# A change to a kernel

A Trainium2 kernel in raw Bass. Each change is traced through the code before it is run; then its result is given, and at the end why.

## The inputs

From the reference program:

~~~python
kernel_name = 'mk_conv_attn_hybrid_d2_conv_nchw96_8a6215'
~~~

The reference program's inputs, by name, type and shape:

~~~text
x: float32 [16, 96, 64, 64]
L0_conv_in_proj_w: float32 [384, 96]
L0_conv_conv2d_w: float32 [192, 1, 3, 3]
L0_conv_m_in_proj_w: float32 [384, 192]
L0_conv_m_conv1d_w: float32 [192, 1, 3]
L0_conv_m_conv1d_b: float32 [192]
L0_conv_m_x_proj_w: float32 [44, 192]
L0_conv_m_dt_proj_w: float32 [192, 12]
L0_conv_m_dt_proj_b: float32 [192]
L0_conv_m_A_log: float32 [192, 16]
L0_conv_m_D: float32 [192]
L0_conv_m_out_proj_w: float32 [192, 192]
L0_conv_out_proj_w: float32 [96, 192]
L1_attn_w1: float32 [192, 96]
L1_attn_bn1_gamma: float32 [192]
L1_attn_bn1_beta: float32 [192]
L1_attn_bn1_mean: float32 [192]
L1_attn_bn1_var: float32 [192]
L1_attn_r: float32 [192, 192]
L1_attn_i: float32 [192, 192]
L1_attn_rb: float32 [192]
L1_attn_ib: float32 [192]
L1_attn_w2: float32 [96, 192]
L1_attn_bn2_gamma: float32 [96]
L1_attn_bn2_beta: float32 [96]
L1_attn_bn2_mean: float32 [96]
L1_attn_bn2_var: float32 [96]
L1_ffn_W1: float32 [384, 96]
L1_ffn_b1: float32 [384]
L1_ffn_W2: float32 [96, 384]
L1_ffn_b2: float32 [96]
~~~

## The kernel

This version passes the check below. Parts that the changes do not touch are left out, as marked.

~~~python
import concourse.bass as bass
from concourse import mybir
from contextlib import ExitStack
F32 = mybir.dt.float32
BF16 = mybir.dt.bfloat16
F16 = mybir.dt.float16
F8 = mybir.dt.float8e5
ALU = mybir.AluOpType
ACT = mybir.ActivationFunctionType
B, C, H, W = 16, 96, 64, 64
L = H * W
DI = 2 * C
NS = 16
G = B // 2
TC = 512
NCH = L // TC
# ... lines 17 to 19 left out
NF = 64
# ... lines 21 to 24 left out
        self.sem, self.names = sem, names.split()
    def after(self, run, name):
        return run * len(self.names) + (self.names.index(name) + 1)
def wait(eng, sem, value):
    if isinstance(value, int) and value <= 0:
        return
    eng.wait_ge(sem, value)
def stand_apart(eng, passed):
    eng.sem_inc(passed, 1)
# ... lines 34 to 38 left out
        def sb(name, shape, dt=F32):
            return ctx.enter_context(nc.sbuf_tensor(name, shape, dt))
# ... lines 41 to 49 left out
        eps = sb("gn_eps", [C, 1])
        gmat = sb("gn_gmat", [C, C])
        ps_m = ctx.enter_context(nc.psum_tensor("gn_ps_m", [C, 512], F32))
        ps_v = ctx.enter_context(nc.psum_tensor("gn_ps_v", [C, 512], F32))
        s_const = ctx.enter_context(nc.semaphore("gn_const"))
        s_zero = ctx.enter_context(nc.semaphore("gn_zero"))
        passed = ctx.enter_context(nc.semaphore("gn_passed"))
# ... lines 57 to 63 left out
        xv = x.rearrange("(g b) c l -> g b c l", b=2)
# ... lines 65 to 129 left out
def scan_stage(nc, xn, w, delta):
    with ExitStack() as ctx:
        def sb(name, shape, dt=F32):
            return ctx.enter_context(nc.sbuf_tensor(name, shape, dt))
        def sem(name):
            return ctx.enter_context(nc.semaphore(name))
# ... lines 136 to 170 left out
        ot = sb("ot", [C, 2, TC])
        ps_b = ctx.enter_context(nc.psum_tensor("ps_b", [128, 2, TC], F32))
        ps_c = ctx.enter_context(nc.psum_tensor("ps_c", [128, 2, TC], F32))
        ps_y = ctx.enter_context(nc.psum_tensor("ps_y", [128, 2, TC], F32))
# ... lines 175 to 178 left out
        passed = sem("passed")
# ... lines 180 to 207 left out
        stored = sem("stored")
# ... lines 209 to 244 left out
        with nc.Block() as block:
# ... lines 246 to 271 left out
                def mm(out, lhsT, rhs, start, stop):
                    return nc.tensor.matmul(out, lhsT, rhs, start=start, stop=stop)
# ... lines 274 to 490 left out
            def _(dve):
# ... lines 492 to 495 left out
                def body(r, par, t, k, conv, pre, S, post):
                    i1, q, nx = r + 1, r - 1, 1 - par
                    for s in range(UN):
                        U = r * UN + s
                        if pre and s == 0:
                            at = keep_v[:, i1 // 2, i1 % 2, :] if isinstance(i1, int) else keep_v[:, t - 1 + k, 1 - k, :]
# ... lines 502 to 506 left out
                        if S:
# ... lines 508 to 513 left out
                            wait(dve, da_ready, U + 1)
                            wait(dve, p_ready, U - 1)
                            wait(dve, u_ready, U + 1)
                            wait(dve, hst_kept, U - (UN - 1))
                            for j in range(2):
                                ins = nc.vector.tensor_tensor_scan(
                                    h[:, s % 2, j, :], da[:, s % 2, j, :], u[:, s % 2, j, :],
                                    hst[:, 2 * s + j:2 * s + j + 1], ALU.mult, ALU.add)
                            ins.then_inc(h_ready, 1)
                            if s >= 1 and pre:
# ... lines 524 to 530 stand in the diff
                                nc.vector.scalar_tensor_tensor(
                                    xs[:, pv, tile, :], xs[:, pv, tile, :], cols[:, tile, 4:5],
                                    ps_y[:, (3 * pv + tile) % 2, :], ALU.mult, ALU.add).then_inc(y_out, 1)
                        if post:
                            for n in {4: (0,), 5: (1, 2)}.get(s, ()):
                                wait_step(dve, PEQ, q, f"mo{n}")
                                nc.vector.tensor_tensor(gs[:, nx, n, :], (bank_b, bank_a, bank_b)[n], gs[:, nx, n, :],
                                                        ALU.mult).then_inc(DVQ.sem, 1)
# ... lines 539 to 573 left out
            def _(pool):
# ... lines 575 to 577 left out
                def body(r, par, t, k, conv, pre, S, post):
                    i1, q, nx = r + 1, r - 1, 1 - par
                    for s in range(UN):
                        U = r * UN + s
                        if S:
                            wait(pool, h_ready, U + 1)
                            wait(pool, c_copied, U + 1)
                            wait(pool, ps_ready, U)
                            tt(p[:, :, :], h[:, s % 2, :, :], cc[:, s % 2, :, :], ALU.mult).then_inc(p_ready, 1)
# ... lines 587 to 593 stand in the diff
                                wait_step(pool, AC, rr, f"zs{tile}")
                                tt(zs[:, pv, tile, :], xs[:, pv, tile, :], zs[:, pv, tile, :], ALU.mult)\
                                    .then_inc(yz_ready, 1)
                        if pre:
# ... lines 598 to 607 left out
                            if s in L_AT:
# ... lines 609 to 611 left out
                                tt(lg[:, n, :], lg[:, n, :], dtx[:, nx, n, :], ALU.add).then_inc(PO.sem, 1)
                            if s in D_AT:
                                n = D_AT.index(s)
                                wait_step(pool, PO, i1, f"l{n}")
                                tt(dt_[:, nx, n, :], dt_[:, nx, n, :], lg[:, n, :], ALU.add).then_inc(PO.sem, 1)
                all_runs(pool, body)
def load_consts(sp, sem, pairs):
# ... lines 619 to 625 stand in the diff
        def sem(name):
            return ctx.enter_context(nc.semaphore(name))
        def pb(name, shape):
# ... lines 629 to 640 stand in the diff
        w1 = sb("b1_w1", [C + 1, DI])
        bn = sb("b1_bn", [C + 1, 4, DI])
        eps = sb("b1_eps", [C + 1, 1])
        ps_c = pb("b1_ps_c", [C, 2, TC])
        ps_v = pb("b1_ps_v", [C, 2, TC])
        ps_h = pb("b1_ps_h", [128, 2, TC])
# ... lines 647 to 653 stand in the diff
        copied, normed, fcopied = sem("b1_copied"), sem("b1_normed"), sem("b1_fcopied")
        block = ctx.enter_context(nc.Block())
        xv = x.rearrange("(g b) c l -> g b c l", b=2)
        dv = delta.rearrange("(g k) b c n -> g b c k n", k=NCH)
        @block.sync
        def _(sp):
# ... lines 660 to 691 stand in the diff
            nc.vector.reciprocal(bn[:, 3, :], bn[:, 3, :]).then_inc(s_set, 1)
            dve.wait_ge(s_set, 4)
            nc.vector.tensor_tensor(bn[:, 0, :], bn[:, 0, :], bn[:, 3, :], ALU.mult).then_inc(s_set, 1)
            dve.wait_ge(s_set, 5)
            nc.vector.tensor_tensor(w1[0:C, :], w1[0:C, :], bn[0:C, 0, :], ALU.mult).then_inc(s_set, 1)
# ... lines 697 to 795 stand in the diff
    NE = 33
    with ExitStack() as ctx:
        def sb(name, shape, dt=F32):
            return ctx.enter_context(nc.sbuf_tensor(name, shape, dt))
        def sem(name):
            return ctx.enter_context(nc.semaphore(name))
        at = sb("b2_at", [128, 4, K8, N2])
# ... lines 803 to 811 left out
        Z = sb("b2_z", [128, 2, N2])
        ps_r = ctx.enter_context(nc.psum_tensor("b2_ps_r", [128, 2, TC], F32))
        ps_i = ctx.enter_context(nc.psum_tensor("b2_ps_i", [128, 2, TC], F32))
        ps_d = ctx.enter_context(nc.psum_tensor("b2_ps_d", [128, 2, TC], F32))
        s_w = sem("b2_w_in")
        loaded = [sem(f"b2_loaded{q}") for q in range(4)]
        stored = [sem(f"b2_stored{q}") for q in range(4)]
# ... lines 819 to 917 left out
        def _(pool):
            pool.wait_ge(s_w, 144)
            c3 = coef[:, 2, :, :].rearrange("p b c -> p (b c)")
            with pool.Fori(0, G) as g:
                for e in range(NE):
                    n = g * NE + e
                    pool.wait_ge(u_done, n + 1)
                    nc.gpsimd.tensor_tensor(U[:, e % 2, :], U[:, e % 2, :], c3, ALU.add).then_inc(biased, 1)
                    pool.wait_ge(biased, n + 1)
                    pool.wait_ge(v_done, n + 1)
# ... lines 928 to 934 stand in the diff
        def sem(name):
            return ctx.enter_context(nc.semaphore(name))
        def pb(name, shape):
            return ctx.enter_context(nc.psum_tensor(name, shape, F32))
# ... lines 939 to 956 stand in the diff
        w2 = sb("b3_w2", [C, 2, C])
        bn = sb("b3_bn", [C, 4])
        wf1 = sb("b3_wf1", [C, 4 * C])
        wf2 = sb("b3_wf2", [128, 3, C])
        bf1 = sb("b3_bf1", [128, 3])
        bf2 = sb("b3_bf2", [C, 1])
        wq1 = sb("b3_wq1", [C, 4 * C], F8)
        wq2 = sb("b3_wq2", [128, 3, C], F8)
        bq1 = sb("b3_bq1", [128, 3], F8)
        bq2 = sb("b3_bq2", [C, 1], F8)
        eps = sb("b3_eps", [C, 1])
        ps_y = pb("b3_ps_y", [C, 2, TC])
        ps_o = pb("b3_ps_o", [C, TC])
        ps_c = pb("b3_ps_c", [C, TC])
        ps_v = pb("b3_ps_v", [C, TC])
        ps_f = pb("b3_ps_f", [128, 2, TC])
        ps_g = pb("b3_ps_g", [C, TC])
        s_w, s_set, s_setv = sem("b3_w_in"), sem("b3_set"), sem("b3_setv")
        dd_in = [sem(f"b3_dd_in{b}") for b in range(2)]
        xt_in = [sem(f"b3_xt_in{b}") for b in range(2)]
        dl_in, stored = sem("b3_dl_in"), sem("b3_stored")
        passed = sem("b3_passed")
        added, finished = sem("b3_added"), sem("b3_finished")
        inversed, mixed, centred, varred, up, down = (sem("b3_pe_" + n) for n in
                                                      ("inversed", "mixed", "centred", "varred", "up", "down"))
        y0, scaled, squared, logged, exped, up16, down16 = (sem("b3_act_" + n) for n in
                                                            ("y0", "scaled", "squared", "logged", "exped", "up16",
                                                             "down16"))
        y1, summed, copied, quant, relued, cast8, o_done = (sem("b3_dve_" + n) for n in
                                                            ("y1", "summed", "copied", "quant", "relued", "cast8",
                                                             "o"))
        block = ctx.enter_context(nc.Block())
# ... lines 989 to 995 stand in the diff
                (cen[:, :], w["centre"]), (avg[:, :], w["average"]), (fi[:, :], w["idft1"]),
# ... lines 997 to 1070 stand in the diff
            dve.wait_ge(s_set, 2)
            nc.vector.reciprocal(bn[:, 3:4], bn[:, 3:4]).then_inc(s_setv, 1)
            nc.vector.tensor_copy(wq1[:, :], wf1[:, :], saturate=False)
            nc.vector.tensor_copy(wq2[:, :, :], wf2[:, :, :], saturate=False)
            nc.vector.tensor_copy(bq1[:, :], bf1[:, :], saturate=False)
            nc.vector.tensor_copy(bq2[:, :], bf2[:, :], saturate=False).then_inc(s_setv, 1)
            dve.wait_ge(s_setv, 2)
            nc.vector.tensor_tensor(bn[:, 0:1], bn[:, 0:1], bn[:, 3:4], ALU.mult).then_inc(s_setv, 1)
            nc.vector.tensor_copy(bf1[:, :], bq1[:, :])
            nc.vector.tensor_copy(bf2[:, :], bq2[:, :]).then_inc(s_setv, 1)
            dve.wait_ge(s_setv, 4)
# ... lines 1082 to 1182 stand in the diff
    spec = nc.dram_tensor("spectrum", (G, 2, 32, NF, 2, DI), F32, kind="Internal").ap()
    back = nc.dram_tensor("spectrum_back", (G, 2, NF, 32, 2, DI), F32, kind="Internal").ap()
    group_norm_stage(nc, w["x"], w["group_mean"], xn)
    scan_stage(nc, xn, w, delta)
    spectrum_in_stage(nc, w["x"], delta, w, spec)
    spectrum_mix_stage(nc, spec, w, back)
    output_stage(nc, w["x"], delta, back, w, out)
# ... lines 1190 to 1201 left out
        for part in range(3):
# ... lines 1203 to 1215 left out
    n2 = np.arange(NF)[:, None]
# ... lines 1217 to 1321 left out
~~~

## The check

Each version is built for the chip and then run in the instruction-level simulator with its race detector on. The run must end, and the outputs must be finite and agree with the reference within bounds. A version can fail by a data race, a semaphore race, a deadlock, NaN or inf, wrong values, a read of memory that it has not written, or a refusal by the build. The simulator fills memory that was never written with NaN and refuses most reads of bytes that still belong to an earlier tile.

## Change 1, to the kernel above

~~~diff
--- before.py
+++ after.py
@@ -524,7 +524,7 @@
                                 keep_states(U - 1, s - 1, par)
                         if s == 0 and S and not (isinstance(r, int) and r == 0):
                             keep_states(U - 1, UN - 1, 1 - par)
-                        for tile, at, mine in ((0, 10, S), (1, 18, S), (2, 2, post)):
+                        for tile, at, mine in ((0, 10, S), (1, 18, S), (2, 1, post)):
                             if s == at and mine:
                                 rr, pv = (r, par) if tile < 2 else (r - 1, 1 - par)
                                 wait(dve, y_summed, rr * UN + 8 * (tile + 1))
@@ -587,7 +587,7 @@
                             wait(pool, p_ready, U + 1)
                             wait(pool, y_summed, U - 1)
                             tt(ps[:, s % 2, :], p[:, 0, :], p[:, 1, :], ALU.add).then_inc(ps_ready, 1)
-                        for tile, at, mine in ((0, 10, S), (1, 18, S), (2, 2, post)):
+                        for tile, at, mine in ((0, 10, S), (1, 18, S), (2, 1, post)):
                             if s == at and mine:
                                 rr, pv = (r, par) if tile < 2 else (r - 1, 1 - par)
                                 wait(pool, y_out, rr * 3 + (tile + 1))
@@ -619,7 +619,21 @@
     for tile, src in pairs:
         sp.dma_start(tile, src).then_inc(sem, 16)
     return 16 * len(pairs)
+def chunk_steps(eng, step, steps_after):
+    for i in range(2 * NCH):
+        step(0, i)
+    with eng.Fori(1, G - 1) as g:
+        for i in range(2 * NCH):
+            step(g, i)
+    for i in range(2 * NCH + steps_after):
+        step(G - 1, i)
+def chunk_behind(g, i, lag):
+    k = i - lag
+    if isinstance(g, int) and not 0 <= g * 2 * NCH + k < B * NCH:
+        return None
+    return g * (2 * NCH) + k, k % (2 * NCH), g * 2 + k // NCH
 def spectrum_in_stage(nc, x, delta, w, spec):
+    NJ = NF // NCH
     with ExitStack() as ctx:
         def sb(name, shape, dt=F32):
             return ctx.enter_context(nc.sbuf_tensor(name, shape, dt))
@@ -629,12 +643,13 @@
             return ctx.enter_context(nc.psum_tensor(name, shape, F32))
         xt = sb("b1_xt", [C, 2, L])
         dl = sb("b1_dl", [C, 2, NCH, TC])
-        tn = sb("b1_tn", [C, L])
-        tp = sb("b1_tp", [C + 1, NF, NF])
-        lv = sb("b1_lv", [C, L])
+        ts = sb("b1_sum", [C, 2, TC])
+        tn = sb("b1_tn", [C, 4, TC])
+        lv = sb("b1_lv", [C, 4, TC])
+        tp = sb("b1_tp", [C + 1, 2, TC])
         sq = sb("b1_sq", [C, 2, TC])
-        h0 = sb("b1_h0", [128, NF // 2, DI])
-        fa = sb("b1_fa", [128, NF // 2, DI])
+        h0 = sb("b1_h0", [128, 2, 2, 2, DI])
+        fa = sb("b1_fa", [128, 2, NF // 2, DI])
         cen = sb("b1_cen", [C, C])
         avg = sb("b1_avg", [C, C])
         f1 = sb("b1_f1", [128, 128])
@@ -647,7 +662,7 @@
         ps_f = pb("b1_ps_f", [128, 2, TC])
         s_w, s_set = sem("b1_w_in"), sem("b1_set")
         loaded = [sem(f"b1_loaded{b}") for b in range(2)]
-        stored = sem("b1_stored")
+        stored = [sem(f"b1_stored{b}") for b in range(2)]
         added = sem("b1_added")
         squared, logged, exped, relued = sem("b1_squared"), sem("b1_logged"), sem("b1_exped"), sem("b1_relued")
         centred, varred, hid, four = sem("b1_centred"), sem("b1_varred"), sem("b1_hid"), sem("b1_four")
@@ -660,32 +675,45 @@
             load_consts(sp, s_w, [(cen[:, :], w["centre"]), (avg[:, :], w["average"]), (f1[:, :], w["dft1"]),
                                   (w1[0:C, :], w["w1"]),
                                   (bn[:, :, :], w["bn1"].to_broadcast([C + 1, 4, DI]))])
-            with sp.Fori(0, G) as g:
+            def load(g, b):
+                wait(sp, added, (g * 2 + (b - 1)) * NCH)
+                sp.dma_start(xt[:, b, :], xv[g, b]).then_inc(loaded[b], 16)
+                sp.dma_start(dl[:, b, :, :], dv[g, b]).then_inc(loaded[b], 16)
+            def store(g, b):
+                sp.wait_ge(fcopied, (g * 2 + b) * (2 * NCH) + 2 * NCH)
+                for par in range(2):
+                    for ri in range(2):
+                        p0 = 64 * par + 32 * ri
+                        sp.dma_start(spec[g, ri, :, par::2, b, :], fa[p0:p0 + 32, b, :, :]).then_inc(stored[b], 16)
+            load(0, 0)
+            load(0, 1)
+            with sp.Fori(1, G) as g:
                 for b in range(2):
-                    r = g * 2 + b
-                    sp.wait_ge(centred, g * (2 * NCH))
-                    if b:
-                        sp.wait_ge(centred, g * (2 * NCH))
-                    sp.dma_start(xt[:, b, :], xv[g, b]).then_inc(loaded[b], 16)
-                    sp.dma_start(dl[:, b, :, :], dv[g, b]).then_inc(loaded[b], 16)
-                for b in range(2):
-                    r = g * 2 + b
-                    sp.wait_ge(fcopied, r * 12 + 12)
-                    for par in range(2):
-                        for ri in range(2):
-                            p0 = 64 * par + 32 * ri
-                            sp.dma_start(spec[g, ri, :, par::2, b, :], fa[p0:p0 + 32, :, :]).then_inc(stored, 16)
-            sp.wait_ge(stored, B * 64)
+                    load(g, b)
+                    store(g - 1, b)
+            store(G - 1, 0)
+            store(G - 1, 1)
+            for b in range(2):
+                sp.wait_ge(stored[b], G * 64)
         @block.gpsimd
         def _(pool):
             nc.gpsimd.memset(eps[:, :], BN_EPS).then_inc(s_set, 1)
             pool.wait_ge(s_set, 1)
             nc.gpsimd.memset(tp[C:C + 1, :, :], 1.0).then_inc(s_set, 1)
-            with pool.Fori(0, G) as g:
-                for b in range(2):
-                    pool.wait_ge(loaded[b], g * 32 + 32)
-                    nc.gpsimd.tensor_tensor(xt[:, b, :], xt[:, b, :], dl[:, b, :, :].rearrange("c k n -> c (k n)"),
-                                            ALU.add).then_inc(added, 1)
+            def step(g, i):
+                at = chunk_behind(g, i, 0)
+                if at:
+                    c, k, r = at
+                    b, j = k // NCH, k % NCH
+                    if j == 0:
+                        pool.wait_ge(loaded[b], g * 32 + 32)
+                    wait(pool, centred, c - 1)
+                    tokens = xt[:, b, :].rearrange("c (n1 n2) -> c n2 n1", n2=NF)[:, NJ * j:NJ * (j + 1), :]
+                    change = dl[:, b, :, :].rearrange("c k n -> c (k n)")\
+                        .rearrange("c (n1 n2) -> c n2 n1", n2=NF)[:, NJ * j:NJ * (j + 1), :]
+                    nc.gpsimd.tensor_tensor(ts[:, k % 2, :].rearrange("c (a n) -> c a n", a=NJ), tokens, change, ALU.add)\
+                      .then_inc(added, 1)
+            chunk_steps(pool, step, 0)
         @block.vector
         def _(dve):
             dve.wait_ge(s_set, 3)
@@ -697,99 +725,101 @@
             nc.vector.tensor_tensor(bn[:, 2, :], bn[:, 2, :], bn[:, 0, :], ALU.mult).then_inc(s_set, 1)
             dve.wait_ge(s_set, 7)
             nc.vector.tensor_tensor(w1[C:C + 1, :], bn[C:C + 1, 1, :], bn[C:C + 1, 2, :], ALU.subtract).then_inc(s_set, 1)
-            with dve.Fori(0, G) as g:
-                for b in range(2):
-                    r = g * 2 + b
-                    dve.wait_ge(hid, r * 16)
-                    for k in range(NCH):
-                        dve.wait_ge(centred, r * NCH + (k + 1))
-                        nc.vector.tensor_copy(tn[0:C, k * TC:(k + 1) * TC], ps_c[:, k % 2, :]).then_inc(copied, 1)
-                    dve.wait_ge(exped, r + 1)
-                    dve.wait_ge(copied, r * NCH + NCH)
-                    nc.vector.tensor_tensor(tp[0:C, :, :].rearrange("p b a -> p a b"),
-                                            tn[:, :].rearrange("p (a b) -> p a b", a=NF),
-                                            lv[:, :].rearrange("p (a b) -> p a b", a=NF), ALU.mult).then_inc(normed, 1)
-                    dve.wait_ge(stored, r * 64)
-                    for m in range(12):
-                        dve.wait_ge(four, r * 12 + (m + 1))
-                        nc.vector.tensor_copy(fa[:, :, :].rearrange("p j c -> p (j c)")[:, m * TC:(m + 1) * TC],
-                                              ps_f[:, m % 2, :]).then_inc(fcopied, 1)
+            def step(g, i):
+                at = chunk_behind(g, i, 4)
+                if at:
+                    c, k, r = at
+                    wait(dve, exped, c + (2 - k % 2))
+                    wait(dve, copied, c + 1)
+                    wait(dve, hid, (c - 1) * 2)
+                    nc.vector.tensor_tensor(tp[0:C, k % 2, :], tn[:, k % 4, :], lv[:, k % 4, :], ALU.mult)\
+                      .then_inc(normed, 1)
+                at = chunk_behind(g, i, 1)
+                if at:
+                    c, k, r = at
+                    wait(dve, centred, c + 1)
+                    nc.vector.tensor_copy(tn[:, k % 4, :], ps_c[:, k % 2, :]).then_inc(copied, 1)
+                at = chunk_behind(g, i, 6)
+                if at:
+                    c, k, r = at
+                    b, j = k // NCH, k % NCH
+                    if j == 0:
+                        wait(dve, stored[b], (r - b) * 32)
+                    for hf in range(2):
+                        wait(dve, four, c * 2 + (hf + 1))
+                        nc.vector.tensor_copy(fa[:, b, 4 * j + 2 * hf:4 * j + 2 * hf + 2, :],
+                                              ps_f[:, hf, 0:2 * DI].rearrange("p (a c) -> p a c", a=2)).then_inc(fcopied, 1)
+            chunk_steps(dve, step, 6)
         @block.scalar
         def _(act):
             act.wait_ge(s_w, 5 * 16)
             act.wait_ge(s_set, 2)
             nc.scalar.activation(bn[:, 3, :], bn[:, 3, :], ACT.Sqrt, bias=eps[:, :]).then_inc(s_set, 1)
-            with act.Fori(0, G) as g:
-                for b in range(2):
-                    r = g * 2 + b
-                    act.wait_ge(normed, r)
-                    for k in range(NCH + 1):
-                        if k < NCH:
-                            act.wait_ge(copied, r * NCH + (k + 1))
-                            if k >= 2:
-                                act.wait_ge(varred, r * NCH + (k - 1))
-                            else:
-                                act.wait_ge(varred, r * NCH)
-                            nc.scalar.activation(sq[:, k % 2, :], tn[:, k * TC:(k + 1) * TC], ACT.Square).then_inc(squared, 1)
-                        if k >= 1:
-                            act.wait_ge(varred, r * NCH + k)
-                            nc.scalar.activation(lv[:, (k - 1) * TC:k * TC], ps_v[:, (k - 1) % 2, :], ACT.Ln,
-                                                 bias=eps[0:C, :]).then_inc(logged, 1)
-                    act.wait_ge(logged, r * NCH + NCH)
-                    nc.scalar.activation(lv[:, :], lv[:, :], ACT.Exp, scale=-0.5).then_inc(exped, 1)
-                    act.wait_ge(four, r * 12)
-                    for j in range(16):
-                        act.wait_ge(hid, r * 16 + (j + 1))
-                        nc.scalar.activation(h0[:, 2 * j:2 * j + 2, :],
-                                             ps_h[:, j % 2, 0:2 * DI].rearrange("p (a c) -> p a c", a=2), ACT.Relu)\
+            def step(g, i):
+                at = chunk_behind(g, i, 2)
+                if at:
+                    c, k, r = at
+                    wait(act, copied, c + 1)
+                    wait(act, varred, c - 1)
+                    nc.scalar.activation(sq[:, k % 2, :], tn[:, k % 4, :], ACT.Square).then_inc(squared, 1)
+                at = chunk_behind(g, i, 5)
+                if at:
+                    c, k, r = at
+                    wait(act, four, (c - 1) * 2)
+                    for hf in range(2):
+                        wait(act, hid, c * 2 + (hf + 1))
+                        nc.scalar.activation(h0[:, k % 2, hf, :, :],
+                                             ps_h[:, hf, 0:2 * DI].rearrange("p (a c) -> p a c", a=2), ACT.Relu)\
                           .then_inc(relued, 1)
+                at = chunk_behind(g, i, 2)
+                if at:
+                    c, k, r = at
+                    wait(act, varred, c + 1)
+                    wait(act, normed, c - 3)
+                    nc.scalar.activation(lv[:, k % 4, :], ps_v[:, k % 2, :], ACT.Ln, bias=eps[0:C, :]).then_inc(logged, 1)
+                    if k % 2 == 1:
+                        wait(act, logged, c + 1)
+                        pair = lv[:, k % 4 - 1:k % 4 + 1, :]
+                        nc.scalar.activation(pair, pair, ACT.Exp, scale=-0.5).then_inc(exped, 2)
+            chunk_steps(act, step, 5)
         @block.tensor
         def _(pe):
             pe.wait_ge(s_w, 5 * 16)
             pe.wait_ge(s_set, 8)
-            with pe.Fori(0, G) as g:
-                for b in range(2):
-                    r = g * 2 + b
-                    pe.wait_ge(added, r + 1)
-                    for k in range(NCH + 1):
-                        if k < NCH:
-                            n = r * NCH + (k - 1) if k >= 1 else None
-                            if k >= 2:
-                                pe.wait_ge(copied, r * NCH + (k - 1))
-                                pe.wait_ge(squared, r * NCH + (k - 1))
-                            else:
-                                pe.wait_ge(copied, r * NCH)
-                                pe.wait_ge(squared, r * NCH)
-                            nc.tensor.matmul(ps_c[:, k % 2, :], cen[:, :], xt[:, b, k * TC:(k + 1) * TC],
-                                             start=True, stop=True).then_inc(centred, 1)
-                        if k >= 1:
-                            pe.wait_ge(squared, r * NCH + k)
-                            if k >= 3:
-                                pe.wait_ge(logged, r * NCH + (k - 2))
-                            else:
-                                pe.wait_ge(logged, r * NCH)
-                            nc.tensor.matmul(ps_v[:, (k - 1) % 2, :], avg[:, :], sq[:, (k - 1) % 2, :],
-                                             start=True, stop=True).then_inc(varred, 1)
-                    pe.wait_ge(normed, r + 1)
-                    for j in range(16):
-                        if j >= 2:
-                            pe.wait_ge(relued, r * 16 + (j - 1))
-                        else:
-                            pe.wait_ge(relued, r * 16)
+            def mm(out_, lhsT, rhs):
+                return nc.tensor.matmul(out_, lhsT, rhs, start=True, stop=True)
+            def step(g, i):
+                at = chunk_behind(g, i, 1)
+                if at:
+                    c, k, r = at
+                    wait(pe, added, c + 1)
+                    wait(pe, copied, c - 1)
+                    mm(ps_c[:, k % 2, :], cen[:, :], ts[:, k % 2, :]).then_inc(centred, 1)
+                at = chunk_behind(g, i, 5)
+                if at:
+                    c, k, r = at
+                    wait(pe, normed, c + 1)
+                    for hf in range(2):
+                        wait(pe, relued, c * 2 + (hf - 1))
                         for a in range(2):
-                            n2 = 2 * (2 * j + a)
-                            ins = nc.tensor.matmul(ps_h[:, j % 2, a * DI:(a + 1) * DI], tp[:, n2:n2 + 2, :], w1[:, :],
-                                                   start=True, stop=True)
+                            pair = 2 * hf + a
+                            ins = mm(ps_h[:, hf, a * DI:(a + 1) * DI], tp[:, k % 2, pair * 128:(pair + 1) * 128], w1[:, :])
                         ins.then_inc(hid, 1)
-                    for m in range(12):
-                        pe.wait_ge(relued, r * 16 + min(16, ((m + 1) * TC - 1) // (2 * DI) + 1))
-                        if m >= 2:
-                            pe.wait_ge(fcopied, r * 12 + (m - 1))
-                        else:
-                            pe.wait_ge(fcopied, r * 12)
-                        nc.tensor.matmul(ps_f[:, m % 2, :], f1[:, :],
-                                         h0[:, :, :].rearrange("p j c -> p (j c)")[:, m * TC:(m + 1) * TC],
-                                         start=True, stop=True).then_inc(four, 1)
+                at = chunk_behind(g, i, 2)
+                if at:
+                    c, k, r = at
+                    wait(pe, squared, c + 1)
+                    wait(pe, logged, c - 1)
+                    mm(ps_v[:, k % 2, :], avg[:, :], sq[:, k % 2, :]).then_inc(varred, 1)
+                at = chunk_behind(g, i, 6)
+                if at:
+                    c, k, r = at
+                    for hf in range(2):
+                        wait(pe, relued, c * 2 + (hf + 1))
+                        wait(pe, fcopied, c * 2 + (hf - 1))
+                        mm(ps_f[:, hf, 0:2 * DI], f1[:, :], h0[:, k % 2, hf, :, :].rearrange("p a c -> p (a c)"))\
+                            .then_inc(four, 1)
+            chunk_steps(pe, step, 6)
 def spectrum_mix_stage(nc, spec, w, back):
     K8 = 8
     N2 = 2 * DI
@@ -928,7 +958,7 @@
                     pool.wait_ge(z_done, g * NE + (e - 1) if e >= 1 else g * NE)
                     nc.gpsimd.tensor_tensor(Q[:, e % 2, :], U[:, e % 2, :], V[:, e % 2, :], ALU.subtract).then_inc(subbed, 1)
 def output_stage(nc, x, delta, back, w, out):
-    JG = 8
+    NJ = NF // NCH
     with ExitStack() as ctx:
         def sb(name, shape, dt=F32):
             return ctx.enter_context(nc.sbuf_tensor(name, shape, dt))
@@ -939,18 +969,19 @@
         dd = sb("b3_dd", [128, 2, NF // 2, DI])
         xt = sb("b3_xt", [C, 2, L])
         dl = sb("b3_dl", [C, NCH, TC])
-        t1 = sb("b3_t1", [C, L])
-        tn = sb("b3_tn", [C, L])
-        lv = sb("b3_lv", [C, L])
+        ot = sb("b3_out", [C, L])
+        t1 = sb("b3_t1", [C, 8, TC])
+        tn = sb("b3_tn", [C, 4, TC])
+        lv = sb("b3_lv", [C, 4, TC])
         sq = sb("b3_sq", [C, 2, TC])
-        xq = sb("b3_xq", [C, L], F8)
+        xq = sb("b3_xq", [C, 2, TC], F8)
         ysb = sb("b3_y", [C, 2, 2, TC])
         ob = sb("b3_ob", [C, 2, TC])
         y16 = sb("b3_y16", [128, 3, TC], F16)
         r16 = sb("b3_r16", [128, 3, TC], F16)
-        h8 = sb("b3_h8", [128, 3, TC], F8)
+        h8 = sb("b3_h8", [128, 2, 3, TC], F8)
         g16 = sb("b3_g16", [C, TC], F16)
-        o16 = sb("b3_o16", [C, TC], F16)
+        o16 = sb("b3_o16", [C, 2, TC], F16)
         cen = sb("b3_cen", [C, C])
         avg = sb("b3_avg", [C, C])
         fi = sb("b3_fi", [128, 128])
@@ -989,7 +1020,10 @@
         xv = x.rearrange("(g b) c l -> g b c l", b=2)
         ov = out.rearrange("(g b) c l -> g b c l", b=2)
         dv = delta.rearrange("(g k) b c n -> g b c k n", k=NCH)
-        N_W = 11
+        def of_chunk(tokens, k):
+            return tokens.rearrange("c (n1 n2) -> c n2 n1", n2=NF)[:, NJ * k:NJ * (k + 1), :]
+        def by_n2(tile):
+            return tile.rearrange("c (a n) -> c a n", a=NJ)
         @block.sync
         def _(sp):
             n_w = load_consts(sp, s_w, [
@@ -997,74 +1031,108 @@
                 (w2[:, 0, :], w["w2"][0]), (w2[:, 1, :], w["w2"][1]), (bn[:, :], w["bn2"]), (wf1[:, :], w["wf1"]),
                 (wf2[:, :, :].rearrange("p a b -> p (a b)"), w["wf2"]), (bf1[:, :], w["bf1"]), (bf2[:, :], w["bf2"])])
             assert n_w == 160
-            with sp.Fori(0, G) as g:
-                for b in range(2):
-                    r = g * 2 + b
-                    sp.wait_ge(inversed, g * (2 * JG))
-                    for par in range(2):
-                        for ri in range(2):
-                            p0 = 64 * par + 32 * ri
-                            sp.dma_start(dd[p0:p0 + 32, b, :, :],
-                                         back[g, ri, par::2, :, b, :].rearrange("n k c -> k n c"))\
-                              .then_inc(dd_in[b], 16)
-                    sp.wait_ge(summed, g * (2 * JG))
-                    sp.dma_start(xt[:, b, :], xv[g, b]).then_inc(xt_in[b], 16)
-                    sp.wait_ge(added, r)
-                    sp.dma_start(dl[:, :, :], dv[g, b]).then_inc(dl_in, 16)
+            def load(g, b):
+                r = g * 2 + b
+                wait(sp, inversed, (r - 1) * NCH)
+                for par in range(2):
+                    for ri in range(2):
+                        p0 = 64 * par + 32 * ri
+                        sp.dma_start(dd[p0:p0 + 32, b, :, :], back[g, ri, par::2, :, b, :].rearrange("n k c -> k n c"))\
+                          .then_inc(dd_in[b], 16)
+                wait(sp, summed, (r - 1) * NCH)
+                sp.dma_start(xt[:, b, :], xv[g, b]).then_inc(xt_in[b], 16)
+                wait(sp, added, r * NCH)
+                sp.dma_start(dl[:, :, :], dv[g, b]).then_inc(dl_in, 16)
+            load(0, 0)
+            load(0, 1)
+            with sp.Fori(1, G) as g:
+                load(g, 0)
+                load(g, 1)
         @block.gpsimd
         def _(pool):
             nc.gpsimd.memset(eps[:, :], BN_EPS).then_inc(s_set, 1)
-            with pool.Fori(0, G) as g:
-                for b in range(2):
-                    r = g * 2 + b
-                    pool.wait_ge(xt_in[b], g * 16 + 16)
-                    pool.wait_ge(dl_in, r * 16 + 16)
-                    nc.gpsimd.tensor_tensor(xt[:, b, :], xt[:, b, :], dl[:, :, :].rearrange("c k n -> c (k n)"),
-                                            ALU.add).then_inc(added, 1)
-                    for k in range(NCH):
-                        pool.wait_ge(o_done, r * NCH + (k + 1))
-                        sl = slice(k * TC, (k + 1) * TC)
-                        nc.gpsimd.tensor_tensor(t1[:, sl], t1[:, sl], o16[:, :], ALU.add).then_inc(finished, 1)
-                    pool.wait_ge(finished, r * NCH + NCH)
-                    pool.dma_start(ov[g, b], t1[:, :]).then_inc(stored, 16)
+            def add(b, part):
+                sl = slice(part * TC, (part + 1) * TC)
+                nc.gpsimd.tensor_tensor(xt[:, b, sl], xt[:, b, sl], dl[:, part, :], ALU.add).then_inc(added, 1)
+            pool.wait_ge(xt_in[0], 16)
+            pool.wait_ge(dl_in, 16)
+            for part in range(NCH):
+                add(0, part)
+            def step(g, i):
+                now = chunk_behind(g, i, 0)
+                if now and i % NCH >= 4 and chunk_behind(g, i, -NCH):
+                    n = i // NCH + 1
+                    if i % NCH == 4:
+                        pool.wait_ge(xt_in[n % 2], g * 16 + (n // 2) * 16 + 16)
+                        pool.wait_ge(dl_in, g * 32 + (n * 16 + 16))
+                    for part in range(2):
+                        add(n % 2, 2 * (i % NCH - 4) + part)
+                late = chunk_behind(g, i, 8)
+                if late:
+                    c, k, r = late
+                    wait(pool, o_done, c + 1)
+                    if k % NCH == 0:
+                        wait(pool, stored, r * 16)
+                    nc.gpsimd.tensor_tensor(of_chunk(ot[:, :], k % NCH), by_n2(t1[:, k % 8, :]), by_n2(o16[:, k % 2, :]),
+                                            ALU.add).then_inc(finished, 1)
+                    if k % NCH == NCH - 1:
+                        wait(pool, finished, c + 1)
+                        at = ov[r // 2, r % 2] if isinstance(r, int) else ov[g - 1 + i // NCH, 1 - i // NCH]
+                        pool.dma_start(at, ot[:, :]).then_inc(stored, 16)
+            chunk_steps(pool, step, 8)
             pool.wait_ge(stored, B * 16)
         @block.scalar
         def _(act):
             act.wait_ge(s_w, 160)
             act.wait_ge(s_set, 1)
             nc.scalar.activation(bn[:, 3:4], bn[:, 3:4], ACT.Sqrt, bias=eps[:, :]).then_inc(s_set, 1)
-            act.wait_ge(s_setv, 7)
-            with act.Fori(0, G) as g:
-                for b in range(2):
-                    r = g * 2 + b
-                    for j in range(JG + 1):
-                        if j < JG:
-                            act.wait_ge(inversed, r * JG + (j + 1))
-                            act.wait_ge(mixed, r * JG + max(j - 1, 0))
-                            nc.scalar.activation(ysb[:, j % 2, 0, :], ps_y[:, 0, :], ACT.Copy).then_inc(y0, 1)
-                        if j >= 1:
-                            act.wait_ge(mixed, r * JG + j)
-                            act.wait_ge(summed, r * JG + max(j - 2, 0))
-                            nc.scalar.activation(ob[:, (j - 1) % 2, :], ps_o[:, :], ACT.Identity,
-                                                 scale=bn[:, 0:1], bias=bn[:, 1:2]).then_inc(scaled, 1)
-                    act.wait_ge(quant, r * NCH)
-                    for k in range(NCH):
-                        act.wait_ge(copied, r * NCH + (k + 1))
-                        act.wait_ge(varred, r * NCH + max(k - 1, 0))
-                        nc.scalar.activation(sq[:, k % 2, :], tn[:, k * TC:(k + 1) * TC], ACT.Square).then_inc(squared, 1)
-                        act.wait_ge(varred, r * NCH + (k + 1))
-                        nc.scalar.activation(lv[:, k * TC:(k + 1) * TC], ps_v[:, :], ACT.Ln,
-                                             bias=eps[:, :]).then_inc(logged, 1)
-                    act.wait_ge(logged, r * NCH + NCH)
-                    nc.scalar.activation(lv[:, :], lv[:, :], ACT.Exp, scale=-0.5).then_inc(exped, 1)
-                    for k in range(NCH):
-                        for m in range(3):
-                            act.wait_ge(up, r * (3 * NCH) + (3 * k + m + 1))
-                            act.wait_ge(relued, r * (3 * NCH) + max(3 * k + m - 2, 0))
-                            nc.scalar.activation(y16[:, m, :], ps_f[:, (3 * k + m) % 2, :], ACT.Copy).then_inc(up16, 1)
-                        act.wait_ge(down, r * NCH + (k + 1))
-                        act.wait_ge(o_done, r * NCH + k)
-                        nc.scalar.activation(g16[:, :], ps_g[:, :], ACT.Copy).then_inc(down16, 1)
+            act.wait_ge(s_setv, 6)
+            def first_layer(at, tiles):
+                if at:
+                    c, k, r = at
+                    for m in tiles:
+                        wait(act, up, c * 3 + (m + 1))
+                        wait(act, relued, c * 3 + (m - 2))
+                        nc.scalar.activation(y16[:, m, :], ps_f[:, (3 * k + m) % 2, :], ACT.Copy).then_inc(up16, 1)
+            def step(g, i):
+                at = chunk_behind(g, i, 3)
+                if at:
+                    c, k, r = at
+                    wait(act, copied, c + 1)
+                    wait(act, varred, c - 1)
+                    nc.scalar.activation(sq[:, k % 2, :], tn[:, k % 4, :], ACT.Square).then_inc(squared, 1)
+                first_layer(chunk_behind(g, i, 6), (0, 1))
+                at = chunk_behind(g, i, 0)
+                if at:
+                    c, k, r = at
+                    wait(act, inversed, c + 1)
+                    wait(act, mixed, c - 1)
+                    nc.scalar.activation(ysb[:, k % 2, 0, :], ps_y[:, 0, :], ACT.Copy).then_inc(y0, 1)
+                first_layer(chunk_behind(g, i, 6), (2,))
+                at = chunk_behind(g, i, 1)
+                if at:
+                    c, k, r = at
+                    wait(act, mixed, c + 1)
+                    wait(act, summed, c - 1)
+                    nc.scalar.activation(ob[:, k % 2, :], ps_o[:, :], ACT.Identity,
+                                         scale=bn[:, 0:1], bias=bn[:, 1:2]).then_inc(scaled, 1)
+                at = chunk_behind(g, i, 3)
+                if at:
+                    c, k, r = at
+                    wait(act, varred, c + 1)
+                    wait(act, quant, c - 3)
+                    nc.scalar.activation(lv[:, k % 4, :], ps_v[:, :], ACT.Ln, bias=eps[:, :]).then_inc(logged, 1)
+                    if k % 2 == 1:
+                        wait(act, logged, c + 1)
+                        pair = lv[:, k % 4 - 1:k % 4 + 1, :]
+                        nc.scalar.activation(pair, pair, ACT.Exp, scale=-0.5).then_inc(exped, 2)
+                at = chunk_behind(g, i, 7)
+                if at:
+                    c, k, r = at
+                    wait(act, down, c + 1)
+                    wait(act, o_done, c)
+                    nc.scalar.activation(g16[:, :], ps_g[:, :], ACT.Copy).then_inc(down16, 1)
+            chunk_steps(act, step, 7)
         @block.vector
         def _(dve):
             dve.wait_ge(s_w, 160)
@@ -1082,101 +1150,115 @@
             nc.vector.tensor_tensor(bn[:, 2:3], bn[:, 2:3], bn[:, 0:1], ALU.mult).then_inc(s_setv, 1)
             dve.wait_ge(s_setv, 5)
             nc.vector.tensor_tensor(bn[:, 1:2], bn[:, 1:2], bn[:, 2:3], ALU.subtract).then_inc(s_setv, 1)
-            dve.wait_ge(s_setv, 6)
-            nc.vector.memset(sq[:, :, :], 0.0).then_inc(s_setv, 1)
-            dve.wait_ge(s_setv, 7)
-            with dve.Fori(0, G) as g:
-                for b in range(2):
-                    r = g * 2 + b
-                    dve.wait_ge(added, r + 1)
-                    for j in range(JG + 1):
-                        if j < JG:
-                            dve.wait_ge(inversed, r * JG + (j + 1))
-                            dve.wait_ge(mixed, r * JG + max(j - 1, 0))
-                            nc.vector.tensor_copy(ysb[:, j % 2, 1, :], ps_y[:, 1, :]).then_inc(y1, 1)
-                        if j == 0:
-                            dve.wait_ge(stored, r * 16)
-                        if j >= 1:
-                            dve.wait_ge(scaled, r * JG + j)
-                            n2 = 8 * (j - 1)
-                            tok = t1[:, :].rearrange("c (n1 n2) -> c n2 n1", n2=NF)[:, n2:n2 + 8, :]
-                            res = xt[:, b, :].rearrange("c (n1 n2) -> c n2 n1", n2=NF)[:, n2:n2 + 8, :]
-                            nc.vector.tensor_tensor(tok, res, ob[:, (j - 1) % 2, :].rearrange("c (a n) -> c a n", a=8),
-                                                    ALU.add).then_inc(summed, 1)
-                    for k in range(NCH):
-                        dve.wait_ge(centred, r * NCH + (k + 1))
-                        nc.vector.tensor_copy(tn[:, k * TC:(k + 1) * TC], ps_c[:, :]).then_inc(copied, 1)
-                    dve.wait_ge(exped, r + 1)
-                    for k in range(NCH):
-                        sl = slice(k * TC, (k + 1) * TC)
-                        dve.wait_ge(copied, r * NCH + (k + 1))
+            def step(g, i):
+                at = chunk_behind(g, i, 5)
+                if at:
+                    c, k, r = at
+                    wait(dve, exped, c + (2 - k % 2))
+                    wait(dve, copied, c + 1)
+                    wait(dve, up, (c - 1) * 3)
+                    stand_apart(dve, passed)
+                    nc.vector.tensor_tensor(xq[:, k % 2, :], tn[:, k % 4, :], lv[:, k % 4, :], ALU.mult, saturate=False)\
+                      .then_inc(quant, 1)
+                at = chunk_behind(g, i, 0)
+                if at:
+                    c, k, r = at
+                    wait(dve, inversed, c + 1)
+                    wait(dve, mixed, c - 1)
+                    nc.vector.tensor_copy(ysb[:, k % 2, 1, :], ps_y[:, 1, :]).then_inc(y1, 1)
+                for m in range(3):
+                    at = chunk_behind(g, i, 6)
+                    if at:
+                        c, k, r = at
+                        wait(dve, up16, c * 3 + (m + 1))
+                        nc.vector.tensor_scalar(r16[:, m, :], y16[:, m, :], bf1[:, m:m + 1], 0.0,
+                                                ALU.add, ALU.max).then_inc(relued, 1)
+                        wait(dve, relued, c * 3 + (m + 1))
+                        if m == 0:
+                            wait(dve, down, c - 1)
                         stand_apart(dve, passed)
-                        nc.vector.tensor_tensor(xq[:, sl], tn[:, sl], lv[:, sl], ALU.mult, saturate=False).then_inc(quant, 1)
-                    for k in range(NCH):
-                        for m in range(3):
-                            n = 3 * k + m
-                            dve.wait_ge(up16, r * (3 * NCH) + (n + 1))
-                            nc.vector.tensor_scalar(r16[:, m, :], y16[:, m, :], bf1[:, m:m + 1], 0.0,
-                                                    ALU.add, ALU.max).then_inc(relued, 1)
-                            dve.wait_ge(relued, r * (3 * NCH) + (n + 1))
-                            if m == 0:
-                                dve.wait_ge(down, r * NCH + k)
-                            stand_apart(dve, passed)
-                            nc.vector.tensor_copy(h8[:, m, :], r16[:, m, :], saturate=False).then_inc(cast8, 1)
-                        dve.wait_ge(down16, r * NCH + (k + 1))
-                        dve.wait_ge(finished, r * NCH + k)
-                        nc.vector.tensor_scalar(o16[:, :], g16[:, :], bf2[:, :], None, ALU.add).then_inc(o_done, 1)
+                        nc.vector.tensor_copy(h8[:, k % 2, m, :], r16[:, m, :], saturate=False).then_inc(cast8, 1)
+                at = chunk_behind(g, i, 1)
+                if at:
+                    c, k, r = at
+                    wait(dve, scaled, c + 1)
+                    if k % NCH == 0:
+                        wait(dve, added, r * NCH + NCH)
+                    wait(dve, finished, c - 7)
+                    nc.vector.tensor_tensor(by_n2(t1[:, k % 8, :]), of_chunk(xt[:, k // NCH, :], k % NCH),
+                                            by_n2(ob[:, k % 2, :]), ALU.add).then_inc(summed, 1)
+                at = chunk_behind(g, i, 2)
+                if at:
+                    c, k, r = at
+                    wait(dve, centred, c + 1)
+                    nc.vector.tensor_copy(tn[:, k % 4, :], ps_c[:, :]).then_inc(copied, 1)
+                at = chunk_behind(g, i, 7)
+                if at:
+                    c, k, r = at
+                    wait(dve, down16, c + 1)
+                    wait(dve, finished, c - 1)
+                    nc.vector.tensor_scalar(o16[:, k % 2, :], g16[:, :], bf2[:, :], None, ALU.add).then_inc(o_done, 1)
+            chunk_steps(dve, step, 7)
         @block.tensor
         def _(pe):
             pe.wait_ge(s_w, 160)
-            pe.wait_ge(s_setv, 7)
+            pe.wait_ge(s_setv, 6)
             def mm(out_, lhsT, rhs, start=True, stop=True):
                 return nc.tensor.matmul(out_, lhsT, rhs, start=start, stop=stop)
-            with pe.Fori(0, G) as g:
-                for b in range(2):
-                    r = g * 2 + b
-                    pe.wait_ge(dd_in[b], g * 64 + 64)
-                    for j in range(JG + 1):
-                        if j < JG:
-                            pe.wait_ge(y0, r * JG + j)
-                            pe.wait_ge(y1, r * JG + j)
-                            for hf in range(2):
-                                for a in range(4):
-                                    ins = mm(ps_y[:, hf, a * 128:(a + 1) * 128],
-                                             dd[:, b, 4 * j + a, hf * C:(hf + 1) * C], fi[:, :])
-                            ins.then_inc(inversed, 1)
-                        if j >= 1:
-                            pe.wait_ge(y0, r * JG + j)
-                            pe.wait_ge(y1, r * JG + j)
-                            pe.wait_ge(scaled, r * JG + (j - 1))
-                            mm(ps_o[:, :], w2[:, 0, :], ysb[:, (j - 1) % 2, 0, :], True, False)
-                            mm(ps_o[:, :], w2[:, 1, :], ysb[:, (j - 1) % 2, 1, :], False, True).then_inc(mixed, 1)
-                    pe.wait_ge(summed, r * JG + JG)
-                    for k in range(NCH + 1):
-                        if k < NCH:
-                            pe.wait_ge(copied, r * NCH + k)
-                            pe.wait_ge(squared, r * NCH + k)
-                            mm(ps_c[:, :], cen[:, :], t1[:, k * TC:(k + 1) * TC]).then_inc(centred, 1)
-                        if k < NCH:
-                            pe.wait_ge(squared, r * NCH + (k + 1))
-                            pe.wait_ge(logged, r * NCH + k)
-                            mm(ps_v[:, :], avg[:, :], sq[:, k % 2, :]).then_inc(varred, 1)
-                    for k in range(NCH + 1):
-                        if k < NCH:
-                            pe.wait_ge(quant, r * NCH + (k + 1))
-                            for m in range(3):
-                                n = 3 * k + m
-                                pe.wait_ge(up16, r * (3 * NCH) + max(n - 1, 0))
-                                stand_apart(pe, passed)
-                                mm(ps_f[:, n % 2, :], wq1[:, m * 128:(m + 1) * 128], xq[:, k * TC:(k + 1) * TC])\
-                                    .then_inc(up, 1)
-                        if k < NCH:
-                            pe.wait_ge(cast8, r * (3 * NCH) + (3 * k + 3))
-                            pe.wait_ge(down16, r * NCH + k)
-                            stand_apart(pe, passed)
-                            for m in range(3):
-                                ins = mm(ps_g[:, :], wq2[:, m, :], h8[:, m, :], m == 0, m == 2)
-                            ins.then_inc(down, 1)
+            def first_layer(at, tiles):
+                if at:
+                    c, k, r = at
+                    wait(pe, quant, c + 1)
+                    for m in tiles:
+                        wait(pe, up16, c * 3 + (m - 1))
+                        stand_apart(pe, passed)
+                        mm(ps_f[:, (3 * k + m) % 2, :], wq1[:, m * 128:(m + 1) * 128], xq[:, k % 2, :]).then_inc(up, 1)
+            def step(g, i):
+                first_layer(chunk_behind(g, i, 6), (0, 1))
+                at = chunk_behind(g, i, 0)
+                if at:
+                    c, k, r = at
+                    b, j = k // NCH, k % NCH
+                    if j == 0:
+                        pe.wait_ge(dd_in[b], g * 64 + 64)
+                    wait(pe, y0, c)
+                    wait(pe, y1, c)
+                    for hf in range(2):
+                        for a in range(4):
+                            ins = mm(ps_y[:, hf, a * 128:(a + 1) * 128], dd[:, b, 4 * j + a, hf * C:(hf + 1) * C],
+                                     fi[:, :])
+                    ins.then_inc(inversed, 1)
+                first_layer(chunk_behind(g, i, 6), (2,))
+                at = chunk_behind(g, i, 1)
+                if at:
+                    c, k, r = at
+                    wait(pe, y0, c + 1)
+                    wait(pe, y1, c + 1)
+                    wait(pe, scaled, c)
+                    mm(ps_o[:, :], w2[:, 0, :], ysb[:, k % 2, 0, :], True, False)
+                    mm(ps_o[:, :], w2[:, 1, :], ysb[:, k % 2, 1, :], False, True).then_inc(mixed, 1)
+                at = chunk_behind(g, i, 2)
+                if at:
+                    c, k, r = at
+                    wait(pe, summed, c + 1)
+                    wait(pe, copied, c)
+                    mm(ps_c[:, :], cen[:, :], t1[:, k % 8, :]).then_inc(centred, 1)
+                at = chunk_behind(g, i, 3)
+                if at:
+                    c, k, r = at
+                    wait(pe, squared, c + 1)
+                    wait(pe, logged, c)
+                    mm(ps_v[:, :], avg[:, :], sq[:, k % 2, :]).then_inc(varred, 1)
+                at = chunk_behind(g, i, 7)
+                if at:
+                    c, k, r = at
+                    wait(pe, cast8, c * 3 + 3)
+                    wait(pe, down16, c)
+                    stand_apart(pe, passed)
+                    for m in range(3):
+                        ins = mm(ps_g[:, :], wq2[:, m, :], h8[:, k % 2, m, :], m == 0, m == 2)
+                    ins.then_inc(down, 1)
+            chunk_steps(pe, step, 7)
 def build(nc, w, out):
     xn = nc.dram_tensor("xn_chunks", (RUNS, 2, C, HALO), F32, kind="Internal").ap()
     delta = nc.dram_tensor("delta_chunks", (RUNS, 2, C, TC), F32, kind="Internal").ap()
~~~

### Trace

1. Diff, in order.
- scan DVE and Pool: the tile 2 output of the previous run moves from `s == 2` to `s == 1` (ps_y, xs, zs, y_out, yz_ready).
- new `chunk_steps` and `chunk_behind`.
- spectrum_in: ts is new, tn, lv, tp and h0 become rings, fa is split by b, `stored` becomes two semaphores, every engine body is rewritten.
- output: JG and N_W go, ot is new, t1, tn, lv, xq, h8 and o16 become rings, the sq memset goes, s_setv thresholds drop from 7 to 6, every body is rewritten.

2. Scan move. At `s == 1` of run r, U = r·UN+1, DVE waits for y_summed at (r-1)·UN+24. If UN is 24, that is U-1. Pool's own `wait(pool, y_summed, U - 1)` asks for the same count in the same step, and DVE has already raised h_ready to U+1. Tile 2 of the previous run sits in bank (3·pv+2)%2: pv=0 gives 0, while tile 0 of the new run uses 3·1%2 = 1; pv=1 gives 1 against 0. Finishing earlier only frees a bank and xs sooner. Could the PE sum of the last step hang on something DVE does after this point? The PE body and the ACT `zs2` position are left out; the printed lines show no such cycle.

3. `chunk_behind`. With g=0, i=0, lag=4: -4 is refused. With g=7, i=21, lag=6: c=127, k=15, accepted; lag 0 at i=16 gives 128, refused. In the loop with g≥1, i=0, lag=6: k=-6, c=16g-6, k%16=10, r=2g-1. All agree.

4. spectrum_in loads. `load(g,b)` waits for added at (2g+b-1)·8: the last read of xt[b] and dl[b] by batch 2g+b-2 is exactly that count. Pool waits for loaded[b] at 32g+32, two DMAs of 16 each per g, with the next pair not issued until those adds finish. No partial count of a later DMA can fill it.

5. ts has 2 slots: Pool for chunk c waits centred c-1, so chunk c-2 was read. ps_c: PE waits copied c-1. sq: ACT waits varred c-1. ps_v: PE waits logged c-1. Each is exactly the previous user of its slot or bank.

6. tn has 4 slots. DVE copies chunk i-1 at step i over chunk i-5. Did ACT finish Square on i-5? No direct squared wait is there. DVE's lag 4 waited exped for i-5 before that multiply; exped follows logged, varred and squared of it. DVE's own read of i-5 was issued earlier on the strict FIFO queue and is a read before a write. Closed.

7. lv. Ln for c waits normed c-3, meaning chunk c-4 is consumed. At odd k it waits logged c+1, then Exp covers slots k%4-1 and k%4 and adds 2. DVE asks c+2 for even k, c+1 for odd k: both equal the end of the pair. For c=0: 2; c=1: 2; c=127 (k=15): 128.

8. tp: DVE waits hid 2(c-1), chunk c-2's count. Row 96 gets ones in `memset(tp[C:C+1...])` before s_set 2, and DVE writes 0:C only. ps_h: PE waits relued 2c+hf-1, the count for chunk c-1, same hf. h0: ACT waits four 2(c-1). ps_f: fcopied 2c+hf-1. Shapes: lhsT 97×128, rhs 97×192, two outputs fill 384 columns of one bank. n2 = 8j+2·pair+parity, so fa index 4j+2hf+a is right.

9. fa: at j==0, `(r - b) * 32` is 64g', four stores of 16 each. SP waits fcopied 16(2g+b)+16, two per chunk times eight. The order load(g,0), store(g-1,0), load(g,1), store(g-1,1): the last needs chunk 16g-1 at DVE step (g,5), whose earlier waits need only load(g,0), already issued. The tail waits both at 512.

10. Cycle check at step i. ACT goes Square(i-2), Relu(i-5), Ln(i-2); PE goes centre(i-1), hidden(i-5), variance(i-2), transform(i-6). Relu needs hidden(i-5), which needs normed from DVE step i-1; variance needs Square, already issued. DVE at even c=i-4 needs Exp for i-3, made in ACT step i-1 from a copy at DVE step i-2. No cycle.

11. Space. spectrum_in is about 32+32+4+8+8+4+4+6+48 KiB plus about 5, near 151 KiB. output is about 173 KiB plus roughly 6 of constants, below 208. PSUM is 8 banks in each.

12. output setup. s_setv: reciprocal 1, casts 2, product 3, bf2 4, product 5, subtract 6. ACT and PE wait for 6. Removing DVE's own wait for 6 exposes nothing, as its body reads bf1 and bf2, covered by the wait for 4. sq is written by Square before PE reads it (`squared, c + 1`), so the removed memset leaves no NaN.

13. output loads. dd[b] waits inversed 8(r-1), xt[b] summed 8(r-1), dl added 8r. Pool in step (g,i) takes n=i//8+1: dl_in 32g+16n+16 is 16(2g+n+1); xt_in for n=2 is 16(g+2). At g=7, i≥8, `chunk_behind(g, i, -NCH)` gives 128 or more, so no ninth pair is awaited. Adds run at i%8 = 4 to 7, two parts each: 8. At (g,4) the load needs summed 16g, reached by DVE at (g,0), whose finished 16g-8 came earlier from Pool.

14. t1 has 8 slots: DVE waits finished c-7, freeing chunk c-8; PE's centring of c-8 precedes that through quant, up, down, o_done. ob: summed c-1; ysb: mixed c-1; ps_y: y0 and y1 at c; ps_o: scaled c; ps_c: copied c; ps_v: logged c; xq: up 3(c-1); y16: relued 3c+m-2; ps_f: up16 3c+m-1, with 3k+m parity equal to 3c+m parity; h8: down c-1; g16: o_done c; o16: finished c-1. All match the previous user.

15. tn in output: copy of i-2 lands on i-6, whose exped DVE already awaited, implying squared. lv: Ln waits quant c-3, freeing c-4.

16. output cycle check. PE: up tiles 0,1 (i-6), inverse(i), up tile 2, mix(i-1), centre(i-2), variance(i-3), down(i-7). PE tile 2 needs ACT's copy of tile 0, which ACT issues before y0(i). DVE issues y1(i) before the three relus, so PE's mix does not hang on it. Down needs cast8 from DVE step i-1. Summed(i-1) needs finished i-9 from Pool step i-1, fed by o_done at DVE step i-2. No cycle.

17. ot and stores. Pool waits stored 16r at k%8==0 and finished c+1 before the DMA. In the loop, i=7 gives k=-1, r=2g-1 and `ov[g-1, 1]`; i=15 gives r=2g and `ov[g, 0]`. Integer trips use r//2, r%2; i=23 at g=7 is r=15. The end waits 256. Token order is n2-major in t1 and o16 and is undone by `of_chunk` on ot.

18. Weighing. No slot, bank or count is left uncovered. The riskiest new access is the 4-slot tn copy with no direct squared wait; `wait(dve, exped, c + (2 - k % 2))` closes it. What remains is the scan move against unseen PE and ACT lines, which could deadlock. The forecast is a pass.

Verdict before the run: it passes the check (chance of passing: 85 in 100).

### Result

The version failed with a data race.

~~~text
RaceCondition: Single-core race (core 0)
WRITE(b1_tn) without proper synchronization with prior op READ(b1_tn) which is DVE instruction #7900, but this WRITE is only synchronized with DVE instructions through #7899.
Prior Instruction I-7924 : DVE TensorTensor wait:S[b1_copied]>=1 out=[dt.float32@b1_tp_set:[[1024, 96], [1, 512]]] in=[dt.float32@b1_tn_set:[[2048, 96], [1, 512]], dt.float32@b1_lv_set:[[2048, 96], [1, 512]]] op=AluOpType.mult  update:S[b1_normed]++1
Current Instruction I-7931 : DVE TensorCopy wait:S[b1_centred]>=5 out=[dt.float32@b1_tn_set:[[2048, 96], [1, 512]]] in=[dt.float32@b1_ps_c_set:[[1024, 96], [1, 512]]]  update:S[b1_copied]++1
~~~

## Trying a fix

The message sets I-7924, the DVE multiply of chunk 0 (`b1_copied`>=1), against I-7931, the DVE copy of chunk 4 (`b1_centred`>=5). Both use `tn` slot 0. DVE issues that read at step 4 and the write at step 5, but has waited on nothing that proves the read finished: `centred` 5 rests on PE's `copied` 3, which is copy 2, just ahead of read #7900. Hence #7899. Step 6 took queue order for completion. The set-off is the four-slot `tensor_copy(tn[:, k % 4, :], ...)`. The repair must show multiply c-4 done before copy c, so `normed` >= c-3; that multiply raises it itself. In `output_stage` the same ring is covered: `inversed` and `up16` follow PE's wait for `quant` of the chunk whose slot is reused.

~~~diff
--- before.py
+++ after.py
@@ -739,4 +739,5 @@
                     c, k, r = at
                     wait(dve, centred, c + 1)
+                    wait(dve, normed, c - 3)
                     nc.vector.tensor_copy(tn[:, k % 4, :], ps_c[:, k % 2, :]).then_inc(copied, 1)
                 at = chunk_behind(g, i, 6)
~~~

Chunk 4 now waits for `normed` 1 and chunk 127 for 124, each the count of the multiply four chunks earlier. DVE issued that multiply one step before, so the wait cannot close a cycle, and no space is added. The other rings of both stages have waits that reach their last user through PE, ACT or Pool. The remaining risk is a second fault in the rewritten `output_stage`, which the stop in the earlier stage could have hidden. Chance of passing: 84 in 100.

The patched version passed the check.

The pass confirms that the one added wait supplies the missing order, and that nothing behind it in `output_stage` stopped the check; the patched version was not run on a chip. It cures the fault, keeps every ring, and gives up only a copy starting before the multiply four chunks back has finished. One reach in the forecast is short: for the last chunks, reuse of `r16` is covered by DVE's own `relued` waits, not through PE, ACT or Pool.

## Why change 1 failed

The rule that decides the case comes from the message: queue order on DVE does not order a read before a later DVE write; a wait or an explicit drain must.

In the passing kernel `tn` held the whole row, and `dve.wait_ge(hid, r * 16)` stood before the next copies. `hid` follows PE's `normed` wait.

A chip would likely be unharmed (not run). The Trainium skill's PSUM page calls the queue strict FIFO, and its VectorE page reports that one intervening op removed even the measured stale read-after-write. Here a copy and a multiply stand between.

The trace in hindsight. Step 6 went wrong. It found the exact pair, then closed it with "DVE's own read of i-5 was issued earlier on the strict FIFO queue and is a read before a write." Following `wait(dve, centred, c + 1)` back to `wait(pe, copied, c - 1)` would have shown coverage only through the copy of chunk i-3, made in DVE step i-2, while the multiply of i-5 belongs to step i-1. In `output_stage`, `wait(dve, relued, c * 3 + (m + 1))` stands between a DVE write and a DVE read of `r16`. That is the opposite edge, but it also hinted that queue order on DVE is not taken for completion.

Step 15 proved only `squared` and never treated DVE's own read of `tn`. Its conclusion holds all the same, and one path is enough to show it: PE there waits `copied, c`, whose last counted copy follows the multiply of i-6 in DVE step i-1. The patched version left those lines alone and passed. Step 18 repeated step 6's error, citing the `exped` wait as closing the access.

To carry over. When a full-length buffer becomes a ring read and rewritten by one engine, check that each rewrite has an explicit drain before it or a semaphore path from completion of the last read of that slot, or of a later compute instruction on that engine. A lag of c - 1 in place of c in another engine's wait can lose it.
